# A change to a kernel

A Trainium2 kernel in raw Bass. Each change is traced through the code before it is run; then its result is given, and at the end why.

## The inputs

From the reference program:

~~~python
kernel_name = 'mk_seq_postln_d1_jaxref_r4_3ed2c7'
~~~

The reference program's inputs, by name, type and shape:

~~~text
L0_attn_x: float32 [8, 1024, 512]
L0_attn_Wq: float32 [512, 512]
L0_attn_bq: float32 [512]
L0_attn_Wk: float32 [512, 512]
L0_attn_bk: float32 [512]
L0_attn_Wv: float32 [512, 512]
L0_attn_bv: float32 [512]
L0_attn_Wo: float32 [512, 512]
L0_attn_bo: float32 [512]
L0_ffn_gate_w: float32 [1408, 512]
L0_ffn_up_w: float32 [1408, 512]
L0_ffn_down_w: float32 [512, 1408]
L0_ffn_gate_s: float32 [1408]
L0_ffn_up_s: float32 [1408]
L0_ffn_down_s: float32 [512]
~~~

## The kernel

This version passes the check below. Parts that the changes do not touch are left out, as marked.

~~~python
from contextlib import ExitStack
import concourse.bass as bass
from concourse import mybir
ALU = mybir.AluOpType
ACT = mybir.ActivationFunctionType
AX = mybir.AxisListType
F32 = mybir.dt.float32
F32R = mybir.dt.float32r
P = 128
E = 512
H = 16
D = E // H
KE = E // P
C = 4
B4 = 4
A8 = 8
I = B4 * A8
Q32 = 32
A4 = 4
OPENING = 4
DIRECT = 2
# ... lines 22 to 27 left out
OPS = 7
EPS = 1e-5
SCALE = float(D) ** -0.5
def at_least(eng, sem, count):
    if isinstance(count, int) and count <= 0:
        return
    eng.wait_ge(sem, count)
def post_ln_layer(nc, x_cols, x_rows, rope, w_qkvo, biases, ffn_w, scales, down_s, eye, head_mask, out):
# ... lines 36 to 41 left out
    UNITS = tiles // 2
# ... lines 43 to 52 left out
    T8, ROWS = 8, 4
# ... lines 54 to 57 left out
    with ExitStack() as ctx:
        def sem(name):
            return ctx.enter_context(nc.semaphore(name))
        def sb(name, shape, dt=F32, within=ctx):
            return within.enter_context(nc.sbuf_tensor(name, shape, dt))
# ... lines 63 to 81 left out
        with ExitStack() as early:
# ... lines 83 to 94 left out
            aT_hi, aT_lo = (sb(name, [P, 2, B4, P], F32R, early) for name in ("aT_hi", "aT_lo"))
# ... lines 96 to 109 left out
            pX = sb("pX", [P, 2, C * B4, A4, H], F32, early)
# ... lines 111 to 113 left out
        x_hi, x_lo = (sb(name, [P, OPS, KH, E], F32R) for name in ("x_hi", "x_lo"))
# ... lines 115 to 123 left out
        slot12 = sb("slot12", [P, 2, OPS, HALF], F32R)
# ... lines 125 to 127 left out
        slot0 = sb("slot0", [P, OPS, HALF], F32R)
# ... lines 129 to 133 left out
        Q1, Q2, Q3, Q4, Q5, Q6, Q7 = range(7)
        QK_BANK = {Q1: BANK_X, Q6: BANK_X, Q7: BANK_X, Q4: BANK_X, Q2: BANK_Z, Q5: BANK_W, Q3: BANK_W}
        K0, K1, QQ0, QQ1 = range(4)
        S1X, S2X, S3X, S4X = range(4)
        S_OF = {Q5: S1X, Q6: S2X, Q7: S3X, Q3: S4X}
        S_ORDER = (Q6, Q7, Q5, Q3)
        S_SUMMED = {Q5: 1, Q7: 2, Q6: 3, Q3: 4}
        PLAIN = 7
        B_ORDER = (Q1, Q2, PLAIN, Q3, Q5, Q6, Q7, Q4)
        T_ORDER = (Q5, Q6, Q7, Q4)
        B_AT = {Q1: 0, Q2: 1, Q6: 2, Q7: 3, Q5: 4, Q4: 5, Q3: 6}
        WQ, WK, WV, WO = range(4)
        wk_raw, wq_raw = wqk_raw[:, 0], wqk_raw[:, 1]
        B_RAW = {Q1: wk_raw[:, 0:KH], Q2: wk_raw[:, KH:KE], Q3: wq_raw[:, KH:KE], Q5: t1_raw[:, :],
                 Q6: wk_raw[:, 0:KH], Q7: wq_raw[:, 0:KH], Q4: wk_raw[:, KH:KE], PLAIN: wq_raw[:, 0:KH]}
# ... lines 149 to 153 left out
        def split_of(m):
            return (aT_hi, aT_lo) if isinstance(m, int) and m == 1 else (a_hi, a_lo)
        def raw_of(m):
            return xc1 if isinstance(m, int) and m == 1 else xc
        def operand(q, m):
            t, h = {Q1: (0, 0), Q2: (0, 1), Q4: (1, 1)}.get(q, (None, None))
# ... lines 160 to 164 left out
        ps_a = ctx.enter_context(nc.psum_tensor("ps_a", [P, 2, E], F32))
        bank_x, bank_z, bank_y = [ps_x[0], ps_s[:, 1]], ps_x[1], ps_s[:, 0]
        acc = [ps_x[2], ps_x[3], ps_a[:, 0], ps_a[:, 1]]
# ... lines 168 to 192 left out
        av_done, ahi_done, alo_done, o_done = sem("av_done"), sem("ahi_done"), sem("alo_done"), sem("o_done")
# ... lines 194 to 224 left out
        def pieces_of(m):
            pieces = []
            for o, base, width, first in ((0, 2 * HALF, HALF, 0), (1, 4 * HALF, E, 0), (2, 4 * HALF, E, PART),
                                          (3, 3 * HALF, HALF, 0), (4, HALF, HALF, 0), (5, 0, HALF, 0)):
                col, at = m * (2 * PART if width == E else PART) + first, 0
# ... lines 230 to 243 left out
        FIRST_PIECES = [sum(len(pieces_of(k)) for k in range(m)) for m in range(OPENING + 1)]
        A22, A12, A11, S1, S2, S3, S4 = range(OPS)
# ... lines 246 to 254 stand in the diff
            return x.rearrange("p k (t r) -> p k t r", r=Q32)
        B11, B21, B12, B22 = blocks(0, 0), blocks(1, 0), blocks(0, 1), blocks(1, 1)
        T1 = B12
        OPERANDS = (B11, B21, even(t2), T1, even(t3), even(t4), B22)
        T_NEEDED = {P7: 1, P5: 2, P6: 3, P4: 4}
        def in_first(n):
            return isinstance(n, int) and n == 0
        def slot_h1(n, j):
            return 3 + j if in_first(n) and 1 <= j < 4 else j % 4 if j < 8 else j % 2
# ... lines 264 to 269 stand in the diff
            return (4, 4, 3)[j % 3] * n + j // 3 + 1
        def run(eng, super_step):
# ... lines 272 to 285 left out
        def _(sp):
# ... lines 287 to 315 left out
            def first_raw(t):
                if t == 0:
                    sp.wait_ge(x1_cols_stored, 16 * C * 4)
                    sp.wait_ge(a_lo_done, 2 * (UNITS - 1))
                    sp.wait_ge(s_lo_done, 4 * (UNITS - DIRECT))
                if t == 4:
                    sp.wait_ge(v_done, 2 * UNITS)
                sp.dma_start(raw[:, t // 4, t % 4], x1_cols[t].rearrange("f e q c -> (f e) (q c)"))\
                  .then_inc(raw_first if t < ROWS else raw_loaded, 16)
# ... lines 325 to 328 left out
                  .then_inc(slot_loaded[0], 16)
            def load_v(m):
# ... lines 331 to 337 stand in the diff
            def load_residual(m, rows=(0, 1)):
                if m == 0:
                    sp.wait_ge(b_lo_done, B_ORDER.index(Q6) + 1)
                    sp.wait_ge(w_summed, T_ORDER.index(Q4) + 1)
                for t in rows:
                    at_least(sp, y_done, 2 * (m - 1) + t + 1)
                    sp.dma_start(res[:, t], x_rows2[m, :, t]).then_inc(res_loaded[t], 16)
# ... lines 345 to 361 left out
            def load_slab(m):
                if not (isinstance(m, int) and m >= UNITS):
                    at_least(sp, f_lo_done, m)
                    for o, at, slab, off, n in (pieces_of(m) if m < OPENING else halved(pieces_of(m), PIECES)):
                        dst = f_all[:, o, at:at + n]
                        sp.dma_start(dst, ffn_w[slab, :, off:off + n])\
                          .then_inc(f_loaded, 16)
# ... lines 369 to 376 left out
                sp.wait_ge(v_biased, 2 * m + 2)
                sp.dma_start(v_out2[m], v_in[:, :]).then_inc(v_stored, 16)
# ... lines 379 to 394 stand in the diff
                if s + 2 < UNITS:
                    load_x(s + 2)
            load_slab(0)
            load_x(2)
            store_v(0)
            load_v(0)
            store_v(1)
            load_slab(1)
            load_x(3)
            store_slab(0)
            for s in range(DIRECT, UNITS):
# ... lines 406 to 412 stand in the diff
                  .then_inc(slot_loaded[i], 16)
            def load_raw(n, t):
                at_least(sp, blo_done, OPS * n)
                sp.dma_start(raw[:, t // ROWS, t % ROWS], x1_cols_supers[n, t]).then_inc(raw_loaded, 16)
            def load_rows(n, h):
                if is_last(n) and h == 1:
                    sp.wait_ge(blo_done, OPS * SUPERS)
                    sp.wait_ge(z_added[1], ROWS * n)
                elif h == 0:
                    at_least(sp, z_added[1], ROWS * n)
# ... lines 423 to 429 stand in the diff
                    if isinstance(n, int):
# ... lines 431 to 440 left out
            def others(n, j):
                now, last, next_ = super_of(n, 0), super_of(n, 1), super_of(n, -1)
                tail = isinstance(n, int) and n == SUPERS
                if isinstance(n, int) and n == 0 and j == 0:
                    load_v(UNITS - 1)
# ... lines 446 to 460 left out
            def rest_of_attention(j):
                if j == 2:
                    store_x1(UNITS - 3)
                if j == 3:
                    load_residual(UNITS - 1)
# ... lines 466 to 470 left out
                if j == 4:
                    sp.wait_ge(o_done, 2 * UNITS)
# ... lines 473 to 481 left out
            def exact(n):
                now, next_ = super_of(n, 0), super_of(n, -1)
                for j in range(NJ + 1):
                    if now is not None:
                        if j > 0 and (j + 2 < NJ or next_ is not None):
                            sp.wait_ge(p_done[P3], NJ * n + j)
                            load_slot((j - 1) % 3, j + 2 if j + 2 < NJ else (j - 1) % 3)
                    others(n, j)
            def load_low(n, j):
                at_least(sp, p_done[P3], NJ * n + j)
# ... lines 492 to 500 left out
            def general(n):
                now = super_of(n, 0)
                for j in range(NJ):
                    if now is not None:
                        load_low(n, j)
                        if isinstance(n, int) and n == 0 and j < 8:
                            if j == 5:
                                sp.wait_ge(o_done, 2 * UNITS)
# ... lines 509 to 523 left out
                others(n, NJ)
            sp.wait_ge(f_hi_stored, 2 * 16 * SLABS)
# ... lines 526 to 531 stand in the diff
                run(sp, exact)
            with sp.Else():
# ... lines 534 to 537 left out
        def _(pe):
# ... lines 539 to 550 left out
            def weights_made(q):
                pe.wait_ge(b_hi_done, B_ORDER.index(q) + 1)
                pe.wait_ge(b_lo_done, B_ORDER.index(q) + 1)
# ... lines 554 to 564 left out
            def block_of_qk(q, m, ahead=None):
                t = {Q1: 0, Q2: 0, Q4: 1}.get(q)
                if t is not None:
                    inputs_of_tile(m, t)
                else:
                    pe.wait_ge(s_hi_done, 4 * (m - DIRECT) + S_ORDER.index(q) + 1)
                    pe.wait_ge(s_lo_done, 4 * (m - DIRECT) + S_ORDER.index(q) + 1)
                first = isinstance(m, int) and m == DIRECT
                if first:
                    weights_made(q)
                if q == Q1:
                    if first:
                        pe.wait_ge(q0_made, DIRECT)
                    else:
                        pe.wait_ge(k1_made, m)
                elif q == Q2:
                    if first:
                        pe.wait_ge(q1_made, DIRECT)
                    else:
                        pe.wait_ge(k0_made, m)
                    at_least(pe, y_done, 2 * (m - 3) + 1)
                elif q == Q6:
                    pe.wait_ge(qk_s1_made, m - DIRECT + 1)
                elif q == Q7:
                    pe.wait_ge(qk_u2_made, m - DIRECT + 1)
                elif q == Q4:
                    pe.wait_ge(qk_u3_made, m - DIRECT + 1)
                elif q == Q5:
                    pe.wait_ge(v_biased, 2 * m + 1)
                    pe.wait_ge(q0_made, m)
                else:
                    pe.wait_ge(q1_made, m + 1)
                hi, lo = operand(q, m)
                w_hi, w_lo = weights_of(q)
                for k in range(KH):
                    last = three(ps_x[QK_BANK[q]][:, :], hi[:, k], lo[:, k], w_hi[:, k], w_lo[:, k],
                                 k == 0 and q in (Q1, Q2, Q5), k == KH - 1, ahead if k == KH - 1 else None)
                last.then_inc(qk_done[q], 1)
            def project_v(m, t, ahead=None):
                inputs_of_tile(m, t)
                bank = BANK_Y if t else BANK_W
                if isinstance(m, int) and m == 1:
                    bank = BANK_Z if t else BANK_X
                    pe.wait_ge(k1_made if t else k0_made, 1)
                elif isinstance(m, int) and m == DIRECT:
                    pe.wait_ge(k1_made if t else k0_made, 2)
                elif not isinstance(m, int) or m > DIRECT:
                    pe.wait_ge(v_biased, 2 * (m - 1) + t + 1)
                    if t == 0:
                        pe.wait_ge(q0_made, m)
                    else:
                        pe.wait_ge(y_done, 2 * (m - 3) + 2)
                hi, lo = split_of(m)
                for k in range(KE):
                    if isinstance(m, int) and m == 0:
                        pe.wait_ge(wv_hi_done, k + 1)
                        pe.wait_ge(wv_lo_done, k + 1)
                    last = three(ps_x[bank][:, :], hi[:, t, k], lo[:, t, k], wv_hi[:, k], wv_lo[:, k],
                                 k == 0, k == KE - 1, ahead if k == KE - 1 else None)
                last.then_inc(v_done, 1)
            def project_heads(m, t):
                ending = isinstance(m, int) and m >= UNITS - 2
# ... lines 627 to 634 stand in the diff
                elif t == 0:
                    pe.wait_ge(k0_made, m + 3)
# ... lines 637 to 641 left out
                for k in range(KE):
                    last = three(ps_x[bank][:, :], aT_hi[:, t, k], aT_lo[:, t, k], wo_hi[:, k], wo_lo[:, k],
                                 k == 0, k == KE - 1)
                last.then_inc(o_done, 1)
            def inputs_of_av(m):
                pe.wait_ge(spread_done, m + 1)
                pe.wait_ge(v8_loaded, 16 * (m + 1))
                at_least(pe, ahi_done, 2 * m)
                at_least(pe, alo_done, 2 * m)
            def inputs_of_score(m):
# ... lines 652 to 659 stand in the diff
                                rows = slice(64 * r, 64 * r + 64)
                                cols = slice(256 * t + 64 * b, 256 * t + 64 * b + 64)
                                last = pe.matmul(ps_a[32 * c:32 * c + 32, r, cols]
                                                 .rearrange("p (h j) -> p j h", j=A4),
                                                 v8[rows, t, B4 * c + b], pX[rows, c // 2, 4 * b + 2 * (c % 2) + t],
                                                 start=True, stop=True, skip_group_check=True)
                last.then_inc(av_done, 1)
            def score(m, parts=range(B4)):
                for b in parts:
                    for x in range(2):
                        for g in range(A8 // 2):
                            for r in range(2):
                                rows = slice(64 * r, 64 * r + 64)
                                i = A8 * b + 2 * g + x
                                last = pe.matmul(ps_s[32 * g:32 * g + 32, r]
                                                 .rearrange("p (b c t x k) -> p b x t c k", b=B4, c=2, t=2, x=2)[:, b, x],
                                                 qT[rows, :, :, i].rearrange("p t h -> p (t h)"), kX[rows, :, i],
                                                 start=True, stop=True, skip_group_check=True)
                if B4 - 1 in parts:
                    last.then_inc(scores_done, 1)
            def step(u):
                block_of_qk(Q1, u)
                if isinstance(u, int) and u == DIRECT:
                    block_of_qk(Q2, u, lambda: inputs_of_av(u - 2))
                    weigh_values(u - 2)
                    project_v(u, 0, lambda: inputs_of_score(u - 1))
                    score(u - 1)
                else:
                    block_of_qk(Q2, u, lambda: (inputs_of_av(u - 2), inputs_of_score(u - 1)))
                    weigh_values(u - 2)
                    score(u - 1)
                    project_v(u, 0)
                block_of_qk(Q6, u)
                project_v(u, 1)
                block_of_qk(Q7, u)
                project_heads(u - 2, 0)
                block_of_qk(Q4, u)
                block_of_qk(Q5, u)
                project_heads(u - 2, 1)
# ... lines 699 to 718 stand in the diff
            plain_product(0, 0, K_HALVES, BANK_X)
            plain_product(0, 1, K_HALVES, BANK_Z)
# ... lines 721 to 724 left out
            project_v(1, 0, lambda: inputs_of_score(0))
            score(0, (0, 1))
            project_v(1, 1)
            score(0, (2, 3))
# ... lines 729 to 736 left out
            step(DIRECT)
            with pe.Fori(DIRECT + 1, UNITS - 1) as i:
# ... lines 739 to 750 stand in the diff
                    slot = slots[0] if with_lo else slots[j % 3]
                    out = (bank_x[j % 2], bank_z, bank_x[j % 2], bank_y, bank_x[j % 2], bank_x[j % 2], bank_y)[i]
                    if i == P1:
# ... lines 754 to 758 left out
                    if isinstance(n, int) and n == 0 and j == 0 and i == P5:
# ... lines 760 to 763 left out
                    if i == P1:
# ... lines 765 to 768 left out
                    elif i == P2:
# ... lines 770 to 775 left out
                    elif i == P5:
# ... lines 777 to 780 left out
                    elif i == P6:
                        pe.wait_ge(s1_done, c + 1)
                    elif i == P7:
                        pe.wait_ge(u2_done, c + 1)
                    elif i == P4:
# ... lines 786 to 788 left out
                    for k in range(KH):
                        cols = slice(k * P, k * P + P)
                        start, stop = i in (P1, P2, P5) and k == 0, k == KH - 1
# ... lines 792 to 799 left out
                def down(out, h, j, r, first, last):
                    rows = slice(r * P, r * P + P)
                    pe.matmul(out[:, :], h_hi[h][:, rows], wd[:, j], start=first, stop=False, skip_group_check=True)
# ... lines 803 to 807 left out
                def down1(n, j):
                    pe.wait_ge(h1hi_done, NJ * n + j + 1)
                    pe.wait_ge(h1lo_done, NJ * n + j + 1)
                    if isinstance(n, int) and n == 0:
                        pe.wait_ge(dn_loaded[j], 16)
                        if j == 0:
                            pe.wait_ge(y_done, 2 * UNITS)
                            pe.wait_ge(alo_done, 2 * UNITS)
# ... lines 816 to 845 left out
                def super_step(n):
# ... lines 847 to 851 left out
                    first = isinstance(n, int) and n == 0
                    for j in range(NJ):
                        downs = DOWN_LATE.get(j, ()) if first and j < 8 else (j - 2,) if j > 1 else ()
                        if with_lo:
                            if first and j == 4:
                                project_heads(UNITS - 1, 0)
                                project_heads(UNITS - 1, 1)
                            if first and j < 8:
                                for k in downs:
                                    down1(n, k)
                            for i in (P1, P2, P5, P6, P7, P4, P3):
                                if first and j == 3 and i == P4:
                                    inputs_of_av(UNITS - 1)
                                    weigh_values(UNITS - 1)
                                product(n, j, i)
                            if not (first and j < 8):
# ... lines 868 to 874 stand in the diff
                            product(n, j, P7)
                        else:
                            product(n, j, P1)
                            product(n, j, P2)
                            if first and j == 4:
                                project_heads(UNITS - 1, 0)
                                project_heads(UNITS - 1, 1)
                            product(n, j - 1, P4)
                            product(n, j - 1, P3)
                            if first and j == 3:
                                inputs_of_av(UNITS - 1)
                                weigh_values(UNITS - 1)
                            product(n, j, P6)
                            for k in downs:
                                down1(n, k)
                            product(n, j, P5)
                            product(n, j, P7)
                    down1(n, NJ - 2)
                    if not with_lo:
                        product(n, NJ - 1, P4)
                        product(n, NJ - 1, P3)
# ... lines 896 to 918 left out
        def _(act):
            def high_of_wv(k):
                act.wait_ge(wv_loaded[k], 16)
                act.activation(wv_hi[:, k], wvo_raw[:, k], ACT.Copy).then_inc(wv_hi_done, 1)
            def high_of_wo(k):
                act.wait_ge(wv_loaded[k], 2 * 16)
                act.activation(wo_hi[:, k], wvo_raw[:, k], ACT.Copy).then_inc(wo_hi_done, 1)
            def high_of_block(q):
                if q in T_ORDER:
                    act.wait_ge(w_summed, T_ORDER.index(q) + 1)
                else:
                    act.wait_ge({Q1: wk_loaded[0], Q2: wk_loaded[1], PLAIN: wq_loaded[0], Q3: wq_loaded[1]}[q], 16 * KH)
                act.activation(weights_of(q)[0], B_RAW[q], ACT.Copy).then_inc(b_hi_done, 1)
            def high_of_tile(m, t):
# ... lines 933 to 944 left out
                act.activation(split_of(m)[0][:, t].rearrange("p (h k) c -> p h k c", h=2),
                               raw_of(m)[:, 2 * t:2 * t + 2], ACT.Copy).then_inc(a_hi_done, 1)
            def high_of_sum(m, q):
# ... lines 948 to 952 left out
                act.activation(s_hi[:, S_OF[q]], x_sum[:, S_OF[q]], ACT.Copy).then_inc(s_hi_done, 1)
            def spread_k(m, t):
# ... lines 955 to 958 left out
                for c in range(C):
                    last = act.activation(kX[32 * c:32 * c + 32, t, :, c % 2], kT[32 * c:32 * c + 32], ACT.Copy)
# ... lines 961 to 966 left out
            def high_of_slab(m):
                act.wait_ge(f_summed, 4 * m + 4)
                at_least(act, f_hi_stored, 2 * 16 * m)
# ... lines 970 to 980 stand in the diff
            def normalise_x1(m):
                act.wait_ge(shift_done, m + 1)
                at_least(act, x1_stored, 16 * m)
                at_least(act, x1_turned, 2 * m)
                for t in range(2):
                    act.activation(x1_out[:, t], y[:, t], ACT.Identity, bias=shift[:, t:t + 1],
                                   scale=rstd[:, t:t + 1]).then_inc(x1_done, 1)
            def spread_p(m, parts=range(A4)):
                if isinstance(m, int) and m == 0:
# ... lines 990 to 996 stand in the diff
                                          ACT.Copy, scale=own4[:, j:j + 1])
                if A4 - 1 in parts:
                    last.then_inc(spread_done, 1)
            def high_of_x(n, i):
                if isinstance(n, int) and n == 0:
                    act.wait_ge(raw_first, 16 * ROWS)
                    if i not in (P1, P2):
                        act.wait_ge(raw_loaded, 16 * ROWS)
                    act.wait_ge(qk_done[X_OVER[i]], UNITS - DIRECT)
                else:
                    act.wait_ge(raw_loaded, 16 * (T8 * n + ROWS))
                if i in T_NEEDED:
                    act.wait_ge(t_done, 4 * n + T_NEEDED[i])
                at_least(act, p_done[i], NJ * n)
                act.activation(even(x_hi[:, i]), OPERANDS[i], ACT.Copy).then_inc(bhi_done, 1)
            def step(u):
# ... lines 1013 to 1016 left out
                high_of_heads(u - 2)
# ... lines 1018 to 1022 left out
                high_of_sum(u + 1, Q6)
                if not second:
                    normalise_x1(u - 3)
                high_of_slab(u)
                high_of_sum(u + 1, Q7)
                spread_p(u - 1)
                high_of_tile(u + 1, 1)
                high_of_sum(u + 1, Q5)
                spread_k(u, 1)
# ... lines 1032 to 1049 stand in the diff
            for k in range(1, KE):
                high_of_wv(k)
            high_of_block(Q1)
            high_of_block(Q2)
# ... lines 1054 to 1059 left out
            high_of_block(Q6)
# ... lines 1061 to 1063 left out
            high_of_block(Q7)
            high_of_block(Q4)
            high_of_slab(0)
# ... lines 1067 to 1071 left out
            spread_p(0)
            spread_k(1, 1)
            high_of_sum(2, Q6)
            high_of_sum(2, Q7)
            high_of_sum(2, Q5)
            high_of_slab(1)
# ... lines 1078 to 1082 left out
            def copy_s1(n, j):
                c = NJ * n + j
                act.wait_ge(p_done[P1], c + 1)
                at_least(act, hid1_done, c if j == 0 else c - 1)
                act.activation(sg1[:, j % 2], bank_x[j % 2][:, :], ACT.Copy).then_inc(s1_done, 1)
            def copy_u3(n, j):
                c = NJ * n + j
                act.wait_ge(p_done[P7], c + 1)
# ... lines 1091 to 1093 left out
                act.activation(hid2[:, j], bank_x[j % 2][:, :], ACT.Copy).then_inc(u3_done, 1)
# ... lines 1095 to 1098 left out
            def high_of_hid1(n, j):
# ... lines 1100 to 1104 left out
                if in_first(n):
                    if 1 <= j < 4:
                        act.wait_ge(blo_done, OPS)
                    if j == 5:
                        act.wait_ge(pT_done, 2 * UNITS)
# ... lines 1110 to 1116 stand in the diff
                act.activation(sg2[:, :], sg2[:, :], ACT.Silu, scale=gu_scale[:, 0, j:j + 1]).then_inc(silu2_done, 1)
            def copy_u2(n, j):
                act.wait_ge(p_done[P6], NJ * n + j + 1)
                at_least(act, c12_done, NJ * n + j)
                act.activation(u2[:, :], bank_x[j % 2][:, :], ACT.Copy).then_inc(u2_done, 1)
            def high_of_hid2(n, j):
# ... lines 1123 to 1129 left out
                act.activation(h_hi[slot_h2(j)][:, :], hid2[:, j], ACT.Copy).then_inc(h2hi_done, 1)
# ... lines 1131 to 1137 left out
            def super_step(n):
# ... lines 1139 to 1142 left out
                    act.dma_start(out_supers[last, 1, 2], z[:, 1, 2]).then_inc(out_stored[1], 16)
                    return
# ... lines 1145 to 1150 stand in the diff
                for j in range(NJ + 1):
                    if j > 0:
                        copy_u3(n, j - 1)
                    if first and j == 0:
# ... lines 1155 to 1158 left out
                        high_of_x(0, P4)
                        high_of_x(0, P3)
                        silu_of_c11(0, 0)
                        continue
                    if j < NJ:
                        copy_s1(n, j)
                        if first and j == 2:
                            copy_u2(n, j)
                        if first and j == 3:
                            spread_p(UNITS - 1, (2, 3))
# ... lines 1169 to 1172 left out
                    if j < NJ and not (first and j == 2):
                        copy_u2(n, j)
                    if first and j == 2:
                        spread_p(UNITS - 1, (0, 1))
                    if first and j == 3:
                        high_of_heads(UNITS - 1)
                    if first and j in (1, 3, 7):
                        normalise_x1({1: UNITS - 3, 3: UNITS - 2, 7: UNITS - 1}[j])
# ... lines 1181 to 1186 left out
                for j in range(2, NJ):
                    high_of_hid2(n, j)
                    if next_ is not None and j > 3:
                        high_of_x(next_, X_ORDER[j - 4])
# ... lines 1191 to 1194 left out
        def _(pool):
            def low_of_tile(m, t):
                pool.wait_ge(a_hi_done, 2 * m + t + 1)
                hi, lo = (a[:, t].rearrange("p (h k) c -> p h k c", h=2) for a in split_of(m))
                pool.tensor_tensor(lo, raw_of(m)[:, 2 * t:2 * t + 2], hi.bitcast(F32), ALU.subtract).then_inc(a_lo_done, 1)
            def sums_of_tiles(m):
# ... lines 1201 to 1205 left out
                pool.tensor_tensor(s3, a11, a21, ALU.subtract).then_inc(x_summed, 1)
                pool.wait_ge(x_summed, 4 * (m - DIRECT) + 1)
                pool.tensor_tensor(s2, s1, a11, ALU.subtract).then_inc(x_summed, 1)
                pool.wait_ge(x_summed, 4 * (m - DIRECT) + 3)
                pool.tensor_tensor(s4, a12, s2, ALU.subtract).then_inc(x_summed, 1)
            def low_of_sum(m, q):
                pool.wait_ge(s_hi_done, 4 * (m - DIRECT) + S_ORDER.index(q) + 1)
                i = S_OF[q]
                pool.tensor_tensor(s_lo[:, i], x_sum[:, i], s_hi[:, i].bitcast(F32), ALU.subtract).then_inc(s_lo_done, 1)
            def sum_of_weights(q):
# ... lines 1216 to 1219 left out
                elif q == Q6:
                    pool.wait_ge(wq_loaded[1], 16 * KH)
                    pool.wait_ge(w_summed, T_ORDER.index(Q5) + 1)
                    pool.wait_ge(b_lo_done, B_ORDER.index(Q1) + 1)
                    a, b = B_RAW[Q3], B_RAW[Q5]
                elif q == Q7:
                    pool.wait_ge(w_summed, T_ORDER.index(Q5) + 1)
                    pool.wait_ge(b_lo_done, B_ORDER.index(PLAIN) + 1)
                    a, b = B_RAW[Q3], B_RAW[PLAIN]
                else:
                    pool.wait_ge(w_summed, T_ORDER.index(Q6) + 1)
                    pool.wait_ge(b_lo_done, B_ORDER.index(Q2) + 1)
                    a, b = B_RAW[Q2], B_RAW[Q6]
                pool.tensor_tensor(B_RAW[q], a, b, ALU.subtract).then_inc(w_summed, 1)
# ... lines 1234 to 1238 left out
            def low_of_wo(k):
                pool.wait_ge(wo_hi_done, k + 1)
                pool.tensor_tensor(wo_lo[:, k], wvo_raw[:, k], wo_hi[:, k].bitcast(F32), ALU.subtract)\
# ... lines 1242 to 1254 left out
            def low_of_slab(m):
# ... lines 1256 to 1258 left out
                pool.tensor_tensor(f_lo[:, :, :], f_all[:, 1:10], f_hi[:, :, :].bitcast(F32), ALU.subtract)\
                    .then_inc(f_lo_done, 1)
            def sums_of_slab(m):
# ... lines 1262 to 1270 left out
                pool.tensor_tensor(s3, a11, a21, ALU.subtract).then_inc(f_summed, 1)
                pool.wait_ge(f_summed, 4 * m + 1)
                pool.tensor_tensor(s2, s1, a11, ALU.subtract).then_inc(f_summed, 1)
                pool.wait_ge(f_summed, 4 * m + 3)
                pool.tensor_tensor(s4, a12, s2, ALU.subtract).then_inc(f_summed, 1)
            def step(u):
# ... lines 1277 to 1284 left out
                if not ending:
                    low_of_tile(u + 1, 0)
                    low_of_sum(u + 1, Q6)
# ... lines 1288 to 1317 left out
            def first_sums_of_x():
# ... lines 1319 to 1321 left out
                pool.tensor_tensor(even(t3), B22, B12, ALU.subtract).then_inc(t_done, 1)
                pool.wait_ge(t_done, 1)
                pool.tensor_tensor(T1, B12, B11, ALU.subtract).then_inc(t_done, 1)
                pool.wait_ge(t_done, 2)
                pool.wait_ge(qk_done[Q4], UNITS - DIRECT)
                pool.tensor_tensor(even(t2), B22, T1, ALU.subtract).then_inc(t_done, 1)
            first_sums_of_x()
            for m in range(UNITS - 3, UNITS):
                rstd_of(m)
                if m == UNITS - 3:
                    pool.wait_ge(blo_done, OPS)
# ... lines 1333 to 1364 left out
        def _(dve):
            def low_of_wv(k):
                dve.wait_ge(wv_hi_done, k + 1)
                dve.tensor_tensor(wv_lo[:, k], wvo_raw[:, k], wv_hi[:, k].bitcast(F32), ALU.subtract)\
                   .then_inc(wv_lo_done, 1)
            def low_of_first_tile(t):
                dve.wait_ge(a_hi_done, t + 1)
                hi, lo = (a[:, t].rearrange("p (h k) c -> p h k c", h=2) for a in (a_hi, a_lo))
                dve.tensor_tensor(lo, xc[:, 2 * t:2 * t + 2], hi.bitcast(F32), ALU.subtract).then_inc(a_lo_first, 1)
            def low_of_block(q):
                dve.wait_ge(b_hi_done, B_ORDER.index(q) + 1)
                hi, lo = weights_of(q)
                dve.tensor_tensor(lo, B_RAW[q], hi.bitcast(F32), ALU.subtract).then_inc(b_lo_done, 1)
# ... lines 1378 to 1395 left out
            def second_sum_of_qk(m):
                dve.wait_ge(qk_done[Q6], m - DIRECT + 1)
                at_least(dve, turned[0], 2 * m)
                dve.tensor_tensor(qk_in[:, QQ0], ps_x[BANK_X][:, :], bias[:, WQ], ALU.add).then_inc(qk_u2_made, 1)
            def third_sum_of_qk(m):
                dve.wait_ge(qk_done[Q7], m - DIRECT + 1)
                at_least(dve, turned[0], 2 * m)
                dve.tensor_tensor(qk_in[:, QQ1], ps_x[BANK_X][:, :], bias[:, WQ], ALU.add).then_inc(qk_u3_made, 1)
            def k_of_first(m):
                dve.wait_ge(qk_done[Q2], m - DIRECT + 1)
# ... lines 1406 to 1419 left out
            def add_v_bias(m, t):
# ... lines 1421 to 1424 left out
                first = isinstance(m, int) and m == 1
                bank = ((BANK_X, BANK_Z) if first else (BANK_W, BANK_Y))[t]
# ... lines 1427 to 1439 left out
            def subtract_top(m):
# ... lines 1441 to 1445 left out
                dve.tensor_tensor(prob[:, :], scores, top[:, :].unsqueeze(2).to_broadcast([P, 2 * Q32, H]),
                                  ALU.subtract).then_inc(sub_done, 1)
# ... lines 1448 to 1454 left out
            def scale_prob(m):
                dve.wait_ge(over_done, m + 1)
                dve.tensor_tensor(prob[:, :], prob[:, :], over[:, :].unsqueeze(2).to_broadcast([P, 2 * Q32, H]),
                                  ALU.mult).then_inc(prob_done, 1)
# ... lines 1459 to 1466 left out
            def low_of_heads(m):
                at_least(dve, o_done, 2 * m)
                for r in range(2):
                    dve.wait_ge(ahi_done, 2 * m + r + 1)
                    part = [a[:, :, :, :].rearrange("p t b (g r j) -> p r (t b g) j", r=2, j=A4)[:, r]
# ... lines 1472 to 1477 stand in the diff
                dve.scalar_tensor_tensor(out=shift[:, :], in0=mean_var[:, :, 0], scalar=-1.0, in1=rstd[:, :],
                                         op0=ALU.mult, op1=ALU.mult).then_inc(shift_done, 1)
            def turn_x1(m):
                at_least(dve, x1_cols_stored, 16 * C * m)
                for t in range(2):
                    dve.wait_ge(x1_done, 2 * m + t + 1)
                    dve.transpose(x1_turn[:, t].rearrange("p f k r -> p k f r"),
                                  x1_out[:, t].rearrange("p (k f e) -> p k f e", k=KE, f=KE))\
                       .then_inc(x1_turned, 1)
            def add_residual(m, rows=(0, 1)):
                ending = isinstance(m, int) and m >= UNITS - 2
                banks = (BANK_Y, BANK_W) if ending else (BANK_Z, BANK_Y)
                for t in rows:
                    dve.wait_ge(o_done, 2 * m + t + 1)
# ... lines 1492 to 1503 left out
            def low_of_x(n, i):
                dve.wait_ge(bhi_done, at_of_x(n, i))
                dve.tensor_tensor(even(x_lo[:, i]), OPERANDS[i], even(x_hi[:, i]).bitcast(F32), ALU.subtract)\
                   .then_inc(blo_done, 1)
# ... lines 1508 to 1510 left out
            def rest_of_step(u):
# ... lines 1512 to 1517 left out
                low_of_heads(u - 2)
                subtract_top(u - 1)
                if later:
                    shift_of(u - 3)
                add_v_bias(u, 0)
                second_sum_of_qk(u)
                sums_of_prob(u - 1)
                scale_prob(u - 1)
                add_v_bias(u, 1)
                third_sum_of_qk(u)
                turn_prob(u - 1)
                if later:
                    turn_x1(u - 3)
# ... lines 1531 to 1539 left out
            def last_step(u):
                begin_step(u)
                first_sum_of_qk(u)
# ... lines 1543 to 1564 stand in the diff
                turn_q(u, 0)
            low_of_wv(0)
# ... lines 1567 to 1571 left out
            low_of_block(Q2)
# ... lines 1573 to 1585 left out
            low_of_block(Q6)
            add_v_bias(1, 0)
            dve.wait_ge(late_loaded, 16 * 3)
            dve.tensor_reduce(own4[:, :], ident[:, :].rearrange("p (r j k) -> p j r k", r=2, j=A4), AX.XY,
                              ALU.max).then_inc(own_made, 1)
            subtract_top(0)
            low_of_block(Q7)
# ... lines 1593 to 1596 left out
            scale_prob(0)
# ... lines 1598 to 1610 left out
            def sum_c22(n, j):
                c = NJ * n + j
                dve.wait_ge(p_done[P5], c + 1)
                dve.wait_ge(u3_done, c + 1)
                dve.tensor_tensor(hid2[:, j], bank_y[:, :], hid2[:, j], ALU.add).then_inc(c22_done, 1)
            def sum_c11(n, j):
                c = NJ * n + j
                dve.wait_ge(p_done[P2], c + 1)
                dve.wait_ge(s1_done, c + 1)
                dve.tensor_tensor(sg1[:, j % 2], bank_z[:, :], sg1[:, j % 2], ALU.add).then_inc(c11_done, 1)
            def hidden1(n, j):
                c = NJ * n + j
                dve.wait_ge(p_done[P4], c + 1)
# ... lines 1624 to 1629 left out
            def sum_c12(n, j):
                c = NJ * n + j
                dve.wait_ge(p_done[P3], c + 1)
# ... lines 1633 to 1635 left out
            def low_of_hid1(n, j):
                dve.wait_ge(h1hi_done, NJ * n + j + 1)
                dve.tensor_tensor(h_lo[slot_h1(n, j)][:, :], hid1[:, :], h_hi[slot_h1(n, j)][:, :].bitcast(F32), ALU.subtract)\
# ... lines 1639 to 1647 left out
            def low_of_hid2(n, j):
                dve.wait_ge(h2hi_done, NJ * n + j + 1)
                dve.tensor_tensor(h_lo[slot_h2(j)][:, :], hid2[:, j], h_hi[slot_h2(j)][:, :].bitcast(F32), ALU.subtract)\
                   .then_inc(h2lo_done, 1)
            def sum_t(n, w):
                if isinstance(n, int) and n == 0:
                    dve.wait_ge(raw_first, 16 * ROWS)
                dve.wait_ge(raw_loaded, 16 * (T8 * n + ROWS))
# ... lines 1656 to 1659 left out
                dve.tensor_tensor(out, a, b, ALU.subtract).then_inc(t_done, 1)
# ... lines 1661 to 1740 left out
            def beside_sums(j):
                if j == 2:
                    scale_prob(UNITS - 1)
# ... lines 1744 to 1750 left out
            def rest_of_attention(j):
                if j == 0:
                    low_of_x(0, P4)
                    low_of_x(0, P3)
                    shift_of(UNITS - 3)
# ... lines 1756 to 1759 left out
                if j == 3:
                    low_of_heads(UNITS - 1)
                    turn_x1(UNITS - 3)
                    shift_of(UNITS - 2)
                if j == 4:
                    add_residual(UNITS - 1, (0,))
                if j == 5:
                    shift_of(UNITS - 1)
                    turn_x1(UNITS - 2)
                if j == 8:
                    turn_x1(UNITS - 1)
            def super_step(n):
# ... lines 1772 to 1781 left out
                    normalise_row(last, 3)
                    return
# ... lines 1784 to 1798 stand in the diff
                    if j > 0:
                        sum_c22(n, j - 1)
                    if first:
# ... lines 1802 to 1806 left out
                    if j > 0:
                        hidden1(n, j - 1)
                        if not (first and j == 2):
                            sum_c12(n, j - 1)
                        if first and j == 2:
# ... lines 1812 to 1814 left out
                    if first:
# ... lines 1816 to 1818 left out
                for j in range(2, NJ):
                    low_of_hid2(n, j)
                    if next_ is not None and j > 3:
                        low_of_x(next_, X_ORDER[j - 4])
# ... lines 1823 to 1843 left out
def kernel(**inputs):
# ... lines 1845 to 1849 left out
    NB, S, _ = x.shape
    TB = S // P
    con = np.ascontiguousarray
    by_tile = x.reshape(NB, TB, A8, B4, C, E).transpose(0, 1, 4, 3, 2, 5).reshape(NB * TB, P, E)
# ... lines 1854 to 1867 left out
    arrays = {
        "x_cols": con(by_tile.reshape(NB * TB, P, KE, P).transpose(0, 3, 2, 1)),
# ... lines 1870 to 1886 left out
~~~

## The check

Each version is built for the chip and then run in the instruction-level simulator with its race detector on. The run must end, and the outputs must be finite and agree with the reference within bounds. A version can fail by a data race, a semaphore race, a deadlock, NaN or inf, wrong values, a read of memory that it has not written, or a refusal by the build. The simulator fills memory that was never written with NaN and refuses most reads of bytes that still belong to an earlier tile.

## Change 1, to the kernel above

~~~diff
--- before.py
+++ after.py
@@ -246,9 +246,10 @@
         P1, P2, P6, P5, P7, P4, P3 = range(OPS)
         WEIGHTS = (A11, A12, S2, S1, S3, A22, S4)
         X_ORDER = (P1, P2, P5, P6, P7, P4, P3)
+        X_FIRST = (P1, P2, P6, P5, P7, P4, P3)
         X_OVER = (Q1, Q2, Q6, Q7, Q5, Q4, Q3)
         def at_of_x(n, i):
-            return OPS * n + X_ORDER.index(i) + 1
+            return OPS * n + (X_FIRST if isinstance(n, int) and n == 0 else X_ORDER).index(i) + 1
         def blocks(half, rows):
             return raw[:, rows].rearrange("p t (q k r) -> p k (t q) r", k=KE, r=Q32)[:, half * KH:half * KH + KH]
         def even(x):
@@ -264,6 +265,8 @@
         def last_of_slot(n, j):
             return max((k for k in range(j) if slot_h1(n, k) == slot_h1(n, j)), default=None)
         DOWN_LATE = {5: (0, 1), 6: (2, 3), 7: (4, 5)}
+        def weighed(m):
+            return m + 2 if isinstance(m, int) and m >= UNITS - 2 else m + 1
         def slot_h2(j):
             return (2, 3, 1, 0)[j % 4]
         def in_slot(n, j):
@@ -331,7 +334,7 @@
                 if m == 0:
                     sp.wait_ge(b_lo_done, B_ORDER.index(Q5) + 1)
                     sp.wait_ge(w_summed, T_ORDER.index(Q6) + 1)
-                at_least(sp, av_done, m)
+                at_least(sp, av_done, weighed(m - 1))
                 sp.nop()
                 sp.wait_ge(v_stored, 16 * (m + 1))
                 sp.dma_start(v8[:, :], v_in2[m]).then_inc(v8_loaded, 16)
@@ -379,16 +382,18 @@
             def step(s):
                 load_residual(s - 2)
                 store_slab(s - 1)
-                load_slab(s)
                 if s == UNITS - 1:
+                    load_v(s - 1)
                     for t in range(ROWS):
                         first_raw(t)
-                load_v(s - 1)
+                    load_slab(s)
+                    for t in range(ROWS, T8):
+                        first_raw(t)
+                else:
+                    load_slab(s)
+                    load_v(s - 1)
                 if s > DIRECT:
                     store_x1(s - 3)
-                if s == UNITS - 1:
-                    for t in range(ROWS, T8):
-                        first_raw(t)
                 store_v(s)
                 if s > DIRECT:
                     store_x1_cols(s - 3)
@@ -406,7 +411,6 @@
                 step(s)
             store_slab(UNITS - 1)
             first_slot()
-            load_residual(UNITS - 2)
             def load_slot(i, j):
                 sp.dma_start(slots[i][:, :, :].bitcast(F32),
                              gu_hi[:, :, HALF * j:HALF * j + HALF].rearrange("o p c -> p o c"))\
@@ -423,7 +427,7 @@
                 else:
                     sp.wait_ge(z_added[0], ROWS * n + ROWS)
                 if isinstance(n, int) and n == 0 and h == 0:
-                    sp.wait_ge(av_done, UNITS)
+                    sp.wait_ge(av_done, weighed(UNITS - 1))
                 sp.dma_start(rows_of_x1(n, h)[:, :, :], x1_supers[n, h]).then_inc(xr_loaded[h], 16)
             def store(n, h):
                 for r in range(ROWS):
@@ -526,6 +530,7 @@
             sp.wait_ge(f_lo_stored, 2 * 16 * SLABS)
             sp.wait_ge(lo_seen, SLABS)
             load_slot(1, 1)
+            load_residual(UNITS - 2)
             load_slot(2, 2)
             sp.wait_ge(flag_set, 1)
             with sp.If(sp.value_load(all_exact[0:1, 0:1], min_val=0, max_val=1)):
@@ -627,8 +632,9 @@
                 if isinstance(m, int) and m == 0:
                     pe.wait_ge(wo_hi_done, KE)
                     pe.wait_ge(wo_lo_done, KE)
-                pe.wait_ge(ahi_done, 2 * m + 2)
-                pe.wait_ge(alo_done, 2 * m + 2)
+                by_tile = isinstance(m, int) and m == UNITS - 2
+                pe.wait_ge(ahi_done, 2 * m + (t + 1 if by_tile else 2))
+                pe.wait_ge(alo_done, 2 * m + (t + 1 if by_tile else 2))
                 if ending:
                     pe.wait_ge(y_done, 2 * (m - 1) + (2 if m == UNITS - 2 else t + 1))
                     pe.wait_ge(q0_made, UNITS if t == 1 else UNITS - 1)
@@ -652,8 +658,8 @@
                 at_least(pe, sub_done, m)
                 pe.wait_ge(turned[0], 2 * m + 2)
                 pe.wait_ge(k_spread, 2 * m + 2)
-            def weigh_values(m):
-                for t in range(2):
+            def weigh_values(m, tiles_of_unit=range(2)):
+                for t in tiles_of_unit:
                     for b in range(B4):
                         for r in range(2):
                             for c in range(C):
@@ -699,20 +705,22 @@
                 block_of_qk(Q3, u)
             def last_step(u):
                 block_of_qk(Q1, u)
-                block_of_qk(Q2, u, lambda: inputs_of_score(u - 1))
+                block_of_qk(Q2, u, lambda: inputs_of_av(u - 2))
+                weigh_values(u - 2)
+                project_v(u, 0, lambda: inputs_of_score(u - 1))
                 score(u - 1)
-                project_v(u, 0, lambda: inputs_of_av(u - 2))
-                weigh_values(u - 2)
+                block_of_qk(Q6, u)
                 project_v(u, 1)
-                block_of_qk(Q6, u)
+                block_of_qk(Q7, u)
                 project_heads(u - 2, 0)
-                block_of_qk(Q7, u)
                 block_of_qk(Q5, u)
                 project_heads(u - 2, 1)
                 inputs_of_av(u - 1)
-                weigh_values(u - 1)
+                weigh_values(u - 1, (0,))
                 block_of_qk(Q4, u)
                 block_of_qk(Q3, u)
+                pe.wait_ge(alo_done, 2 * (u - 1) + 1)
+                weigh_values(u - 1, (1,))
             K_HALVES, Q_HALVES = (Q1, Q2), (PLAIN, Q3)
             project_v(0, 0)
             project_v(0, 1)
@@ -739,12 +747,13 @@
                 step(i)
             last_step(UNITS - 1)
             project_heads(UNITS - 2, 0)
+            inputs_of_score(UNITS - 1)
+            score(UNITS - 1, (0, 1))
             pe.wait_ge(lo_reduced, 1)
             pe.wait_ge(k1_made, UNITS)
             pe.matmul(ps_x[BANK_X][0:1, 0:1], lo_top1[:, :], ones[:, :], start=True, stop=True).then_inc(lo_joined, 1)
             project_heads(UNITS - 2, 1)
-            inputs_of_score(UNITS - 1)
-            score(UNITS - 1)
+            score(UNITS - 1, (2, 3))
             def products(with_lo):
                 def product(n, j, i):
                     c = NJ * n + j
@@ -868,7 +877,7 @@
                                 for k in downs:
                                     down1(n, k)
                         elif j == 0:
-                            for i in (P1, P2, P5, P6):
+                            for i in (P1, P2, P6, P5) if first else (P1, P2, P5, P6):
                                 product(n, j, i)
                             if last is not None:
                                 rest_of_down2(last)
@@ -970,11 +979,17 @@
                 at_least(act, f_lo_done, m)
                 act.activation(f_hi[:, :, :], f_all[:, 1:10], ACT.Copy).then_inc(f_hi_done, 1)
             def high_of_heads(m):
-                act.wait_ge(av_done, m + 1)
+                act.wait_ge(av_done, weighed(m))
                 at_least(act, o_done, 2 * m)
                 for r in range(2):
                     act.activation(aT_hi[:, :, :, :].rearrange("p t b (g r j) -> p r (t b g) j", r=2, j=A4)[:, r],
                                    ps_a[:, r].rearrange("p (x j) -> p x j", j=A4), ACT.Copy).then_inc(ahi_done, 1)
+            def high_of_heads_of_tile(m, t):
+                act.wait_ge(av_done, m + t + 1)
+                act.wait_ge(o_done, 2 * m)
+                act.activation(aT_hi[:, t].rearrange("p b (g r j) -> p r (b g) j", r=2, j=A4),
+                               ps_a[:, :, 256 * t:256 * t + 256].rearrange("p r (x j) -> p r x j", j=A4), ACT.Copy)\
+                   .then_inc(ahi_done, 1)
             def exponent(m):
                 act.wait_ge(sub_done, m + 1)
                 act.activation(prob[:, :], prob[:, :], ACT.Exp, scale=SCALE).then_inc(exp_done, 1)
@@ -990,7 +1005,7 @@
                     act.wait_ge(own_made, 1)
                     act.wait_ge(wo_lo_done, KE)
                 act.wait_ge(pT_done, 2 * m + 2)
-                at_least(act, av_done, m)
+                at_least(act, av_done, weighed(m - 1))
                 for j in parts:
                     last = act.activation(pX[:, :, :, j].rearrange("p r (n t) h -> p (r n) t h", t=2),
                                           pT[:, :, :, :].rearrange("p r (n t) (u h) -> p (r n) (t u) h", t=2, u=2)[:, :, ::3],
@@ -1032,18 +1047,18 @@
             def last_step(u):
                 high_of_sum(u, Q3)
                 top_of_slab(u - 1)
+                high_of_heads(u - 2)
+                normalise_x1(u - 3)
                 spread_k(u, 0)
                 exponent(u - 1)
-                high_of_heads(u - 2)
-                normalise_x1(u - 3)
-                high_of_slab(u)
-                spread_p(u - 1)
                 high_of_x(0, P1)
                 high_of_x(0, P2)
+                spread_p(u - 1)
+                high_of_slab(u)
+                high_of_heads_of_tile(u - 1, 0)
                 top_of_slab(u)
-                high_of_heads(u - 1)
-                high_of_x(0, P5)
                 spread_k(u, 1)
+                high_of_heads_of_tile(u - 1, 1)
             high_of_wv(0)
             high_of_tile(0, 0)
             high_of_tile(0, 1)
@@ -1110,7 +1125,7 @@
                     if j == 6:
                         act.wait_ge(spread_done, UNITS)
                     if j == 7:
-                        act.wait_ge(av_done, UNITS)
+                        act.wait_ge(av_done, weighed(UNITS - 1))
                 act.activation(h_hi[slot_h1(n, j)][:, :], hid1[:, :], ACT.Copy).then_inc(h1hi_done, 1)
             def silu_of_c12(n, j):
                 act.wait_ge(c12_done, NJ * n + j + 1)
@@ -1145,6 +1160,7 @@
                 first = isinstance(n, int) and n == 0
                 if first:
                     high_of_x(0, P6)
+                    high_of_x(0, P5)
                     high_of_x(0, P7)
                     exponent(UNITS - 1)
                     act.wait_ge(late_loaded, 16 * 3)
@@ -1472,6 +1488,11 @@
                             for a in (aT_lo, aT_hi)]
                     dve.tensor_tensor(part[0], ps_a[:, r].rearrange("p (x j) -> p x j", j=A4),
                                       part[1].bitcast(F32), ALU.subtract).then_inc(alo_done, 1)
+            def low_of_heads_of_tile(m, t):
+                dve.wait_ge(ahi_done, 2 * m + t + 1)
+                part = [a[:, t].rearrange("p b (g r j) -> p r (b g) j", r=2, j=A4) for a in (aT_lo, aT_hi)]
+                dve.tensor_tensor(part[0], ps_a[:, :, 256 * t:256 * t + 256].rearrange("p r (x j) -> p r x j", j=A4),
+                                  part[1].bitcast(F32), ALU.subtract).then_inc(alo_done, 1)
             def shift_of(m):
                 dve.wait_ge(rstd_done, m + 1)
                 at_least(dve, x1_done, 2 * m)
@@ -1543,22 +1564,22 @@
                 aggregate(u - 3)
                 k_of_first(u)
                 turn_k(u, 0)
+                low_of_heads(u - 2)
+                shift_of(u - 3)
+                turn_x1(u - 3)
                 subtract_top(u - 1)
-                shift_of(u - 3)
                 add_v_bias(u, 0)
+                second_sum_of_qk(u)
                 sums_of_prob(u - 1)
-                low_of_heads(u - 2)
+                scale_prob(u - 1)
                 add_v_bias(u, 1)
-                scale_prob(u - 1)
-                second_sum_of_qk(u)
                 turn_prob(u - 1)
+                third_sum_of_qk(u)
                 add_residual(u - 2, (0,))
-                third_sum_of_qk(u)
                 q_of_second(u)
                 turn_q(u, 1)
-                turn_x1(u - 3)
                 add_residual(u - 2, (1,))
-                low_of_heads(u - 1)
+                low_of_heads_of_tile(u - 1, 0)
                 k_of_second(u)
                 turn_k(u, 1)
                 q_of_first(u)
@@ -1784,15 +1805,16 @@
                 first = isinstance(n, int) and n == 0
                 if first:
                     aggregate(UNITS - 3)
+                    low_of_x(0, P1)
                     dve.wait_ge(lo_seen, SLABS)
                     dve.tensor_reduce(lo_top1[:, :], lo_top[:, :], AX.X, ALU.max).then_inc(lo_reduced, 1)
-                    low_of_x(0, P1)
+                    low_of_heads_of_tile(UNITS - 2, 1)
+                    low_of_x(0, P2)
                     dve.wait_ge(lo_joined, 1)
                     dve.tensor_scalar(all_exact[0:1, :], ps_x[0][0:1, 0:1], 0.0, None, ALU.is_equal).then_inc(flag_set, 1)
-                    low_of_x(0, P2)
+                    low_of_x(0, P6)
                     low_of_x(0, P5)
                     subtract_top(UNITS - 1)
-                    low_of_x(0, P6)
                     low_of_x(0, P7)
                     sum_t(0, 3)
                 for j in range(NJ + 1):
~~~

### Trace

**Step 1. Hunks in order.**
- Tables: `X_FIRST` is new, and `at_of_x` uses it for n = 0 (counts of `bhi_done`, `blo_done`).
- `weighed(m)`: a new `av_done` count.
- `load_v`: waits on `weighed(m - 1)`.
- SP `step`: at s = UNITS-1 the order becomes load_v, raw 0..3, load_slab, raw 4..7.
- `load_residual(UNITS - 2)` moves behind `load_slot(1, 1)`.
- `load_rows`: `av_done` goes to the new count.
- `project_heads`: for UNITS-2 the `ahi_done`/`alo_done` waits go by tile.
- `weigh_values`: takes a tile list. PE `last_step` is reordered, and unit UNITS-2 is weighed in two calls.
- PE tail: the last score is split around the `lo_joined` matmul.
- First product order: P1, P2, P6, P5.
- ACT: `high_of_heads_of_tile`, new `av_done` counts, reordered `last_step`, P5 moved into `super_step`.
- DVE: `low_of_heads_of_tile`, reordered `last_step`, reordered start of `super_step`.

**Step 2. Do the `av_done` counts add up?** Each `weigh_values` call increments once. Units 0..UNITS-3 bring it to UNITS-2. Unit UNITS-2 gives UNITS-1 (tile 0) and UNITS (tile 1). Unit UNITS-1 gives UNITS+1. `weighed(UNITS-3)` = UNITS-2, `weighed(UNITS-2)` = UNITS and `weighed(UNITS-1)` = UNITS+1. `weighed(-1)` is 0, which `at_least` skips; a loop variable gives m+1 as before. The tile form waits `m + t + 1`: UNITS-1 and UNITS. All printed users agree.

**Step 3. Are `ahi_done` and `alo_done` still two per unit?** Each tile helper increments once per tile, so unit UNITS-2 ends at 2(UNITS-1). `project_heads(UNITS-2, 0)` waits 2m+1 and reads only `aT_hi[:, 0]` and `aT_lo[:, 0]`, which the tile-0 helpers wrote. Tile 1 waits 2m+2. `low_of_heads_of_tile` has no `o_done` wait. Its `ahi_done` wait follows an ACT instruction that had waited `o_done >= 2 * m`, so PE's reads of the previous `aT_lo` are finished.

**Step 4. PSUM collision on `ps_a`?** Both tiles live in the same two banks: columns 0..255 and 256..511. After tile 0 is weighed, ACT reads both banks. DVE reads only after `ahi_done` 2m+1. PE writes tile 1 only after `pe.wait_ge(alo_done, 2 * (u - 1) + 1)`, by which time both readers are done. For tile 1, ACT waits UNITS and DVE waits 2m+2. The Trainium skill's PSUM page makes any two engines on one bank and quadrant an error; the waits keep them apart. The tile-1 matmuls use `start=True`, which clears bits and not data, and nothing accumulates there.

**Step 5. Are the new operands legal and correctly laid out?** `aT_hi[:, t]` is [128, 4, 128] with 128 = g16·r2·j4. `(b g)` has strides 128 and 8 with 16 g's, so it is one dimension of 64. The source gives r 2, x 64, j 4, and x = 16b + h matches what `weigh_values` writes at `256 * t + 64 * b`. Three free dimensions already occur in `low_of_x` over `blocks`. Only one DVE input is in PSUM, and outputs go to SBUF. Reading two banks in one instruction is allowed by the advanced-details page.

**Step 6. PE `last_step` against DVE and ACT: is there a cycle?** With u = UNITS-1, PE runs Q1, Q2, weigh(u-2), V0, score(u-1), Q6, V1, Q7, heads0, Q5, heads1, weigh tile 0, Q4, Q3, weigh tile 1.
- Weigh(u-2) needs `spread_done` u-1, from the previous ACT step.
- ACT then does heads(u-2) and normalise(u-3). The latter needs DVE `shift_of(u - 3)`, which follows `low_of_heads(u - 2)`, which needs only ACT's heads(u-2). DVE `turn_x1(u - 3)` waits for that normalise. It closes forward.
- Q7 needs `qk_u2_made`, now before `sums_of_prob`. Q4 needs `qk_u3_made`, which comes after `turn_prob` and does not need Q4.
- Weigh tile 0 needs `spread_p(u-1)`, which needs `turn_prob(u-1)`, already issued before DVE's residual waits.
- DVE tile-0 low precedes `k_of_second`. It waits ACT tile-0 high, which waits weigh tile 0; PE issues that before Q4. Q3 needs `q1_made`, produced earlier on DVE. PE's tile-1 wait is therefore met.

**Step 7. SP at s = UNITS-1.** `load_v(UNITS-2)` waits `av_done` UNITS-2, met by weigh(UNITS-3), which needs only the v8 loaded one step earlier. Its count of 16(UNITS-1) equals `inputs_of_av(u-1)`'s 16u. `first_raw(0)` waits `s_lo_done >= 4 * (UNITS - DIRECT)`, which includes Pool's low of Q3. `load_slab(UNITS-1)` now comes behind it. Would Pool handle that slab before the Q3 low? That would be a cycle. ACT issues `high_of_sum(u, Q3)` first, but Pool's lines 1277 to 1284 and 1288 to 1317 are left out. No printed line shows such an order. `first_raw(4)` waits `v_done` 2·UNITS, and project_v(u,1) depends on neither later SP transfer.

**Step 8. ACT's earlier P1 and P2.** They precede `spread_p(u-1)` and need `raw_first` and `qk_done` of Q1 and Q2, all reached by Step 7 without `spread_p`. `high_of_slab(u)` then needs the slab, which SP issues right after raw 3. Tile-0 high follows it; no term of the slab chain printed needs that tile.

**Step 9. Order of the x operands.** ACT writes P1, P2, P6, P5, P7, P4, P3, and `at_of_x(0, ·)` gives 1..7 in that order. DVE lows run in the same order. P6 needs `t_done` 3 and P5 needs 2; Pool makes all three after Q4. Later supers keep `X_ORDER`. In the exact path P6 waits `s1_done`, from a copy of P1's bank that does not need P5. P5 starts `bank_y` and P6 adds to `bank_x[0]`, so their exchange alters no sum.

**Step 10. The tail.** PE: heads0, half score, `lo_reduced`, the joining matmul, heads1, half score. DVE: P1 low, reduce, tile-1 low, P2 low, wait `lo_joined`. Tile-1 low needs ACT tile-1 high, hence weigh tile 1, issued in `last_step`. `inputs_of_score(UNITS-1)` needs the last turns and `spread_k(u, 1)`, all before these. `subtract_top(UNITS-1)` comes after `lo_joined`, and heads1's `alo_done` comes before it: no circle. `scores_done` rises only with part 3.

**Step 11. The moved residual load.** It waits `y_done` of unit UNITS-3, made in DVE's `last_step`. The SP waits in front (`f_hi_stored`, `f_lo_stored`, `lo_seen`) come from slab work. The place of DVE's add for UNITS-2 is left out, but none of those slab waits names it.

**Step 12. Weighing.** No printed line gives a fault. The riskiest new access is PE's tile-1 write into the `ps_a` banks, closed by the `alo_done` wait of 2(u-1)+1. The remaining doubt is a deadlock through Pool's unseen order around `load_slab(UNITS-1)`. The forecast is that the version passes.

Verdict before the run: it passes the check (chance of passing: 77 in 100).

### Result

The version passed the check. It also gave the right result on a Trainium2 chip.

## Why change 1 passed

A near version failed with a data race:

~~~text
PsumBankConflict: PSUM bank conflict (core 0): Activation READ(ps_a) and the earlier PE WRITE(ps_a) both use PSUM bank 6, partitions 0-31, and nothing orders them: the earlier instruction is PE instruction #6781 and engine Activation is only synchronized with PE instructions through #6768.
Prior Instruction I-3270 :  PE Matmult out=[dt.float32@ps_a_set+256:[[1024, 32], [1, 4], [4, 16]]] in=[dt.float32@pX_set+64:[[2048, 64], [1, 64]], dt.float32@v8_set+512:[[1024, 64], [1, 32]]] start_tensor_calc=True stop_tensor_calc=True tile_size=(64, 32) tile_position=(0, 0) 
[cut]
~~~

From that version to this one:

~~~diff
--- before.py
+++ after.py
@@ -720,4 +720,5 @@
                 block_of_qk(Q4, u)
                 block_of_qk(Q3, u)
+                pe.wait_ge(alo_done, 2 * (u - 1) + 1)
                 weigh_values(u - 1, (1,))
             K_HALVES, Q_HALVES = (Q1, Q2), (PLAIN, Q3)
~~~

Splitting unit `UNITS - 2` is most fragile at the second weighing. Both tiles use the same two banks of `ps_a` and differ only in columns (0 to 255, 256 to 511). ACT's `high_of_heads_of_tile(u - 1, 0)` starts once tile 0's `av_done` arrives, while PE goes on to Q4, Q3 and tile 1.

`pe.wait_ge(alo_done, 2 * (u - 1) + 1)` holds PE back. Earlier units give `alo_done` 2(UNITS-2). One more comes from DVE's tile-0 low part, which itself waits for ACT's tile-0 `ahi_done`. Both readers are then finished.

The near version lacks only that line. Its message names a PE write at `ps_a_set+256`, with `v8_set+512` and `pX_set+64`: the first matmul of tile 1, in bank 6, partitions 0-31. ACT is ordered with PE only through #6768, while the writer is #6781. The 12 instructions between them likely are Q4 and Q3. The ACT instruction is cut from the message; likely it is the tile-0 read.

The rule is the PSUM page's and the message's: two engines on one bank and quadrant need an order, even at disjoint columns. The near version on a chip: not run.

The trace in hindsight. Step 4 decided it, with the very wait that separates the two versions.

False steps:
- Step 7, "needs only the v8 loaded one step earlier": `inputs_of_av` also waits for `spread_done`, `ahi_done` and `alo_done`.
- Step 6, `low_of_heads(u - 2)` "needs only ACT's heads(u-2)": its printed body also waits for `o_done` 2(u-2). That closes no circle, since ACT's `high_of_heads(u - 2)` waits for the same count.
- Step 9, "Pool makes all three after Q4": the printed `qk_done[Q4]` wait stands after the first two increments of `t_done`, so the printed lines put only the third behind it.

Step 7's doubt about Pool's order around the slab rested on left-out lines; the finished run shows no deadlock there. Step 6's claim that `q1_made` comes earlier on DVE, and Step 11's on the slab waits, also rested partly on unprinted bodies.

To carry over. When one unit's PSUM results are split into tiles that share banks, check that the producer's write of the next tile waits for every other engine's read of the previous one, although the columns differ.
